# A change to a kernel

A Trainium2 kernel in raw Bass. Each change is traced through the code before it is run; then its result is given, and at the end why.

## The inputs

From the reference program:

~~~python
kernel_name = 'mk_xattn_ffn_d1_seqx_r2_4f4bd9'
~~~

The reference program's inputs, by name, type and shape:

~~~text
x: float32 [8, 512, 2048]
ctx_4096: float32 [8, 512, 2048]
L0_ffn_A_w: float32 [512, 2048]
L0_ffn_B_w: float32 [2048, 512]
L0_ffn_Wq_w: float32 [16, 2048]
L0_ffn_keys: float32 [64, 16]
~~~

## The kernel

This version passes the check below. Parts that the changes do not touch are left out, as marked.

~~~python
from contextlib import ExitStack
import numpy as np
import concourse.bass as bass
from concourse import mybir
F32 = mybir.dt.float32
F32R = mybir.dt.float32r
ALU = mybir.AluOpType
ACT = mybir.ActivationFunctionType
B, L, D = 8, 512, 2048
P = 128
CH = 512
GPB = D // CH
GROUPS = B * GPB
LT = L // P
CT = CH // P
TOPK = 12
NEG = -3.0e38
EPS = 1e-5
NFFN, EXPERTS, RANK, RDIM, TOPE = 512, 64, 8, 16, 16
SCALING = 2.0
TOKENS = B * L
TT = TOKENS // P
KD = D // P
# ... lines 24 to 29 stand in the diff
    H = L // 2
    p = np.arange(P)
    cos, sin, pi = np.cos, np.sin, np.pi
    def alt(n):
        return 1.0 - 2.0 * (n % 2)
    cyc = [2 * p, 2 * p + 1]
    neg = [8 * p + 1, 8 * p + 5]
    fwd = []
    for par in range(2):
        th = 2 * pi * np.outer(p + 0.5, cyc[par]) / L
        c, s = cos(th), sin(th)
        if par == 0:
            s[:, 0] = alt(p)
        fwd += [c, s]
    no_mean = fwd[0].copy()
    no_mean[:, 0] = 0.0
    fwd.append(no_mean)
    for par in range(2):
        near = 2 * pi * np.outer(p + 0.5, neg[par]) / (2 * L)
        far = 2 * pi * np.outer(255 - p + 0.5, neg[par]) / (2 * L)
        fwd += [(cos(near) - cos(far)) / 2, (cos(near) + cos(far)) / 2,
                (sin(near) + sin(far)) / 2, (sin(near) - sin(far)) / 2]
    t = np.arange(L) + 0.5
    ones = -np.stack([sin(2 * pi * np.outer(t, neg[par]) / (2 * L)).sum(0) for par in range(2)], 1)
    evens, odds = [], []
    for par in range(2):
        even = 2.0 * cos(2 * pi * np.outer(cyc[par], np.arange(P + 1)) / L) / L
        odd = -2.0 * sin(2 * pi * np.outer(cyc[par], np.arange(P + 1)) / L) / L
        odd[:, 0] = 0.0
        if par == 0:
            even[0] = alt(np.arange(P + 1)) / L
            odd[0] = 0.0
            even -= even[:, P:]
        evens.append(even)
        odds.append(odd)
    lags = [evens[0][:, :P], evens[1][:, :P], odds[1], odds[0][:, 1:P]]
    wts = []
    for par in range(2):
        f = cyc[par].copy()
        if par == 0:
            f[0] = H
        th = 2 * pi * np.outer(p, f) / L
        c, s = cos(th), sin(th)
        if par == 0:
            c -= 1.0
            c[0] = (cos(pi * f / 2) - 1.0) / 2
            s[0] = 0.0
# ... lines 77 to 85 left out
        c[0][0], c[1][0] = (c_at + 1.0) / 2, (c_at - 1.0) / 2
        s[0][0], s[1][0] = s_at / 2 - 0.5, s_at / 2
        wts += c + s
    def both(fn, f, length):
        return [2.0 * fn(2 * pi * np.outer(f, n + 0.5) / length) / (2 * L) for n in (p, 255 - p)]
    cyc_cos, cyc_sin = ([both(fn, cyc[par], L) for par in range(2)] for fn in (cos, sin))
    neg_cos, neg_sin = ([both(fn, neg[par], 2 * L) for par in range(2)] for fn in (cos, sin))
    for half, n in enumerate((p, 255 - p)):
        cyc_cos[0][half][0] /= 2
        cyc_sin[0][half][0] = alt(n) / (2 * L)
    back = []
    for sign, tabs in ((1, (neg_sin[0], neg_sin[1], cyc_cos[0])), (-1, (neg_cos[0], neg_cos[1], cyc_sin[0])),
                       (-1, (neg_sin[0], neg_sin[1], cyc_cos[1])), (1, (neg_cos[0], neg_cos[1], cyc_sin[1]))):
        back += [(near + sign * far) / 2 for near, far in tabs]
    def cat(ms):
        return np.ascontiguousarray(np.concatenate(ms, 1).astype(np.float32))
    return {
        "fwd": cat(fwd), "lags": cat(lags), "wts": cat(wts), "back": cat(back), "ones": cat([ones]),
        "ident": np.eye(P, dtype=np.float32),
    }
def build_program(nc, x, ctx, a_w, b_w, wq_w, keys, tables, out):
    with ExitStack() as st:
        place = [st]
        def sb(name, shape, dt=F32):
            return place[0].enter_context(nc.sbuf_tensor(name, shape, dt))
        def under(name, shape):
            with nc.sbuf_tensor(name, shape, F32) as buf:
                return buf
        def ps(name, shape):
            return place[0].enter_context(nc.psum_tensor(name, shape, F32))
        def sem(name):
            return st.enter_context(nc.semaphore(name))
        ident, pace = sb("ident", [P, P]), sb("pace", [P, 32])
        sum_x, square_x = sb("sum_x", [P, LT, GPB]), sb("square_x", [P, LT, GPB])
        total_x, near_mean = sb("total_x", [P, 3, LT]), sb("near_mean", [P, LT])
        bn_x, norm_x = sb("bn_x", [P, LT, GPB, 6]), [sb(f"norm_x{n}", [P, LT, 2]) for n in range(2)]
        rstd2, shift2 = sb("rstd2", [P, TT]), sb("shift2", [P, TT])
        early = ExitStack()
        place[0] = early
        xfs, v_cyc, v_neg = [None, None], [None, None], [None, None]
        xfs[0], half_fold, stat_in = sb("xf0", [P, 4, CH]), sb("half_fold", [P, 4, CH]), sb("stat_in", [P, LT, CH])
        xfs[1], vf = sb("xf1", [P, 4, CH]), sb("vf", [P, 4, CH])
        fwd, v_last = sb("fwd", [P, 13, P]), sb("v_last", [P, CH])
        v_cyc[0], v_neg[0] = sb("v_cyc0", [P, 6, CH]), sb("v_neg0", [P, 6, CH])
        p_f, lags = sb("p_f", [P, 4, CH]), sb("lags", [P, L])
        sb("apart", [P, CH])
        e, pick = sb("e", [P, CT, L]), sb("pick", [P, CT, L])
# ... lines 133 to 140 stand in the diff
        consts = sb("consts", [P, 1 + 2 * LT])
        top, exp_top = sb("top", [P, CT, 16]), sb("exp_top", [P, CT, TOPK])
        neg_max, exp_sum, inv_sum = sb("neg_max", [P, CT]), sb("exp_sum", [P, CT]), sb("inv_sum", [P, CT])
        evac_ps = [ps(f"evac{s}", [P, CH]) for s in range(2)]
        lag_ps = [ps(f"lag{s}", [P, L]) for s in range(2)]
        pair_ps = ps("pair", [P, 4, CH])
        early.close()
        place[0] = st
        rows = [sb(f"rows{n}", [P, D]) for n in range(2)]
        xin, cin = sb("xin", [P, D // 2]), sb("cin", [P, D // 2])
        a_in = under("a_in", [P, KD, NFFN])
        a_lo, a_hi = sb("a_lo", [P, KD, NFFN], F32R), sb("a_hi", [P, KD, NFFN], F32R)
        rows += [sb(f"rows{n}", [P, D]) for n in range(2, RING)]
        xn, xt, xt_full = sb("xn", [P, D]), sb("xt", [P, 2, KD, P], F32R), sb("xt_full", [P, 2, 4, P])
        wq, keys4, q_sb = sb("wq", [P, KD, 32]), sb("keys4", [P, EXPERTS]), sb("q_sb", [P, P])
        best, best_neg, best_exp = sb("best", [P, TOPE]), sb("best_neg", [P, 1]), sb("best_exp", [P, TOPE])
        gate_sum, gate_inv = sb("gate_sum", [P, 1]), sb("gate_inv", [P, 1])
        scores, rest = sb("scores", [P, EXPERTS]), sb("rest", [P, EXPERTS])
        score_exp, gate = sb("score_exp", [P, EXPERTS]), sb("gate", [P, EXPERTS])
        zg = sb("zg", [P, NFFN])
        zt_hi, zt_lo = sb("zt_hi", [P, KN, P], F32R), sb("zt_lo", [P, KN, P], F32R)
        b_in = under("b_in", [P, 4, KN, 512])
        b_lo, b_hi = sb("b_lo", [P, 4, KN, 512], F32R), sb("b_hi", [P, 4, KN, 512], F32R)
        tp_ps = [ps(f"tp{n}", [P, 4, P]) for n in range(2)]
        z_ps, sc_ps, zt_ps = ps("z", [P, NFFN]), ps("score_sums", [P, 512]), ps("zt", [P, KN, P])
        out_ps = [ps(f"out{n}", [P, 512]) for n in range(2)]
        tp_ps.append(ps("tp2", [P, 4, P]))
        start_loaded = [sem(f"start_loaded{n}") for n in range(GPB)]
        tables_loaded, fwd_loaded, x0_half = sem("tables_loaded"), sem("fwd_loaded"), sem("x0_half")
        stat_loaded, stat_used = sem("stat_loaded"), sem("stat_used")
        stat_summed, near_done, var_step = sem("stat_summed"), sem("near_done"), sem("var_step")
        norm_step, root_done, norm_ready = sem("norm_step"), sem("root_done"), sem("norm_ready")
        consts_set, squares_summed = sem("consts_set"), sem("squares_summed")
        x_loaded = [sem(f"x_loaded{n}") for n in range(2)]
        v_loaded, last_loaded, normed = sem("v_loaded"), sem("last_loaded"), sem("normed")
        v1_loaded = sem("v1_loaded")
        x_half, x_ready, v_half, v_ready = sem("x_half"), sem("x_ready"), sem("v_half"), sem("v_ready")
        evac_ready, evac_act, evac_dve, minus_done = sem("evac_ready"), sem("evac_act"), sem("evac_dve"), sem("minus_done")
        dc_scaled, dc_ready, dc_put = sem("dc_scaled"), sem("dc_ready"), sem("dc_put")
        w_copied, cyc_folded, edges_done = sem("w_copied"), sem("cyc_folded"), sem("edges_done")
        pair_ready, prod_ready, add_done = sem("pair_ready"), sem("prod_ready"), sem("add_done")
        lag_ready, cos_copied, lag_folded, low_copied, corr_summed = (
            sem("lag_ready"), sem("cos_copied"), sem("lag_folded"), sem("low_copied"), sem("corr_summed"))
        topk_step, exp_done, inv_done, picked = sem("topk_step"), sem("exp_done"), sem("inv_done"), sem("picked")
        weighted, w_folded, first_folded = sem("weighted"), sem("w_folded"), sem("first_folded")
        even_copied, att_done, stored = sem("even_copied"), sem("att_done"), sem("stored")
        rows_loaded = [[sem(f"rows_loaded{n}_{h}") for h in range(2)] for n in range(RING)]
# ... lines 188 to 211 left out
        def at_group(arr, k, r, off):
            q, later = quarter(r, off)
            return arr[bass.ds(k + later, 1), :, :, q * CH:(q + 1) * CH].rearrange("o p j c -> (o p) j c")
# ... lines 215 to 218 left out
        def is_step(i, n):
            return isinstance(i, int) and i == n
# ... lines 221 to 232 left out
        def prod_x(i, n):
            return n if is_step(i, 0) else 6 * i - 4 + n
        def prod_w(i, n):
            return 6 * i - 2 + n - (2 if is_step(i, GROUPS) else 0)
# ... lines 237 to 242 left out
        W_BLOCKS = (2, 3, 0, 1)
# ... lines 244 to 270 left out
        def later_tile(u):
            return not (isinstance(u, int) and u + 2 >= TT)
# ... lines 273 to 284 left out
        def _(sp):
# ... lines 286 to 289 left out
            def load_last(k, r, off):
                q, later = quarter(r, off)
                row = ctx[bass.ds(k + later, 1), LAST_ROW:LAST_ROW + 1, q * CH:(q + 1) * CH].rearrange("o p c -> (o p) c")
                sp.dma_start(v_last[:], row.broadcast_to((P, CH))).then_inc(last_loaded, 16)
            def load_stat(k, r, dst, signal):
                sp.dma_start(dst, x_t[bass.ds(k + 2, 1), :, :, r * CH:(r + 1) * CH]
                             .rearrange("o p j c -> (o p) j c")).then_inc(signal, 16)
            for q, buf in enumerate((e[:], pick[:], p_f[:], r_f[:, 4:8, :])):
# ... lines 298 to 335 left out
                    sp.dma_start(at_group(att_t, k, r, -1), att_sb[:]).then_inc(stored, 16)
            def load_part(n):
                sp.dma_start(part_of(n, a_in, b_in), a_w[n] if n < 4 else b_w[n - 4]).then_inc(part_loaded[n], 16)
            def load_rows(k, j, h):
                slot = j % RING
                sp.dma_start(rows[slot][:, HALVES[h]], at_tile(out_halves, RING * k + j)[:, HALVES[h]]).then_inc(rows_loaded[slot][h], 16)
            def load_others(k, j, h):
                t = RING * k + j
                if not (is_step(t, 0) and h == 0):
                    sp.wait_ge(c_added, 2 * t + h)
                sp.dma_start(cin[:], at_tile(out_halves, RING * k + partner(j))[:, HALVES[h]]).then_inc(cin_loaded, 16)
                if not (is_step(t, 0) and h == 0):
                    sp.wait_ge(x2_added, 2 * t + h)
                sp.dma_start(xin[:], at_tile(x_halves, t)[:, HALVES[h]]).then_inc(xin_loaded, 16)
            def store_half(u, r, h):
                sp.wait_ge(out_taken, out_at(u - 1, 2 * h + 1) + 1)
                to = at_tile(out_eighths, u - 1, 8) if h == 0 else at_tile(out_quarters, u - 1, 4)
                sp.dma_start(to[:, HALVES[h]], rows[r][:, HALVES[h]]).then_inc(out_stored, 16)
            def last_group(i):
                sp.wait_ge(stored, 16 * GPB)
                sp.wait_ge(pair_ready, pair_x(i - 1, 1) + 1)
                sp.wait_ge(stat_used, LT * (1 + GPB * (B - 1)))
                for h in range(2):
                    load_rows(0, 0, h)
                load_others(0, 0, 0)
                sp.wait_ge(v_ready, i + 1)
                for h in range(2):
                    load_rows(0, 1, h)
                sp.wait_ge(pair_ready, pair_x(i, 1) + 1)
                load_part(0)
                sp.wait_ge(evac_dve, 2 * i + 2)
                sp.wait_ge(dc_ready, i + 1)
                load_part(1)
                load_part(2)
                load_others(0, 0, 1)
                sp.wait_ge(prod_ready, prod_w(i, 3) + 1)
                sp.wait_ge(dc_put, i)
                load_part(3)
                load_others(0, 1, 0)
            def last_step(i):
                sp.wait_ge(evac_ready, evac_wt(i, 3) + 1)
                for h in range(2):
                    load_rows(0, 2, h)
                load_others(0, 1, 1)
                sp.wait_ge(prod_ready, prod_w(i, 1) + 1)
                for h in range(2):
                    load_rows(0, 3, h)
# ... lines 383 to 388 stand in the diff
                load_part(5)
                load_part(6)
                sp.wait_ge(pair_ready, pair_out(i, 1) + 1)
                load_part(7)
            steps(body)
            def tile_step(u, k, r, a, b, f):
                if later_tile(u) and not (isinstance(u, int) and u < 2):
                    sp.wait_ge(out_stored, 16 * (2 * u - 2))
                    load_rows(k, 3 + r, 1)
                if later_tile(u) and b:
                    load_others(k, 3 + r, 1)
                if later_tile(u + 1):
                    load_others(k, 4 + r, 0)
                if is_step(u, 1):
                    sp.wait_ge(stored, 16 * GROUPS)
                if b:
                    store_half(u, r, 0)
                    if later_tile(u + 1):
                        sp.wait_ge(out_stored, 16 * (2 * u - 1))
                        load_rows(k, 4 + r, 0)
                    store_half(u, r, 1)
            each_tile(sp, tile_step)
            sp.wait_ge(out_stored, 2 * 16 * TT)
        @block.tensor
        def _(pe):
            def split_mm(out, lhs_hi, lhs_lo, rhs_hi, rhs_lo, start, stop):
                nc.tensor.matmul(out, lhs_hi, rhs_hi, start=start, stop=False)
                nc.tensor.matmul(out, lhs_hi, rhs_lo, start=False, stop=False)
                return nc.tensor.matmul(out, lhs_lo, rhs_hi, start=False, stop=stop)
            def turn_tile(t, q):
                if q == 0:
                    pe.wait_ge(xn_ready, t + 1)
                n = tp_at(t, q)
                if is_step(t, 0):
                    if q >= 2:
                        pe.wait_ge(tp_lo, n - 1)
                elif q == 0:
                    pe.wait_ge(tp_lo, n)
                elif q == 3:
                    pe.wait_ge(tp_lo, n - 2)
                if is_step(t, 1) and q == 2:
                    pe.wait_ge(att_done, GROUPS)
                for m in range(4):
                    last = nc.tensor.transpose(tp_ps[bank_of(t, q)][:, m, :], xn[:, (4 * q + m) * P:(4 * q + m + 1) * P], ident[:])
                last.then_inc(tp_ready, 1)
            def queries(t, q):
                if is_step(t, 0):
# ... lines 436 to 446 left out
            def body(k, r, a, b, f, s):
# ... lines 448 to 458 left out
                def x_spectrum(n):
                    if n == 0:
                        pe.wait_ge(x_ready, i + 1)
                    if is_step(i, 1):
                        pe.wait_ge(prod_ready, prod_x(0, n) + 1)
# ... lines 464 to 493 left out
                def turn_weights():
# ... lines 495 to 500 left out
                    for l in W_ORDER:
                        if l == 1 and a:
                            pe.wait_ge(evac_act, 6 * i + 6)
                        elif l == 0 and a:
                            pe.wait_ge(prod_ready, prod_x(i, 1) + 1)
# ... lines 506 to 512 left out
                def lag_share(t, row):
                    cols = (slice(0, P), slice(3 * P + 1, L), slice(P, 2 * P), slice(2 * P, 3 * P + 1))[row]
                    return nc.tensor.matmul(lag_ps[t % 2][:, cols], p_f[:, row, t * P:(t + 1) * P], lags[:, cols],
                                            start=True, stop=True)
                def first_corr():
                    if is_step(i, 0):
                        pe.wait_ge(tables_loaded, 16 * 4)
                    pe.wait_ge(add_done, prod_x(i, 0) + 1)
# ... lines 521 to 526 left out
                    pe.wait_ge(add_done, prod_x(i, 1) + 1)
# ... lines 528 to 536 left out
                def weights_spectrum(n):
                    blk = W_BLOCKS[n]
                    if n >= 2:
                        pe.wait_ge(prod_ready, prod_w(i, n - 2) + 1)
                    elif n == 1:
                        pe.wait_ge(cyc_folded, CYC_FOLDS * i)
                    elif a:
                        pe.wait_ge(prod_ready, prod_x(i, 0) + 1)
# ... lines 545 to 548 left out
                    for part in range(2):
                        to = pair_ps[:, 2 * (n % 2) + part, :]
                        if blk < 2:
                            last = nc.tensor.matmul(to, wts[:, 2 * blk + part, :], w_cyc[:, (blk + part) % 2 * 2 + part, :],
                                                    start=True, stop=True)
                        else:
                            for h in range(2):
                                last = nc.tensor.matmul(to, wts[:, 4 * blk - 4 + 2 * part + h, :],
                                                        w_sb[:, 2 - 2 * part + h, :], start=h == 0, stop=h == 1)
                    last.then_inc(pair_ready, 1)
                def out_row(bank, n):
                    row = ((5, 7, 0), (4, 6, 1), (5, 7, 2), (4, 6, 3))[bank][n]
                    return nc.tensor.matmul(pair_ps[:, bank, :], back[:, 3 * bank + n, :], r_f[:, row, :], start=n == 0, stop=n == 2)
# ... lines 562 to 592 left out
                if b:
                    pe.wait_ge(prod_ready, prod_w(i, 2) + 1)
                    pe.wait_ge(add_done, prod_w(i, 1) + 1)
# ... lines 596 to 598 left out
                    pe.wait_ge(prod_ready, prod_w(i, 3) + 1)
# ... lines 600 to 605 left out
                    pe.wait_ge(add_done, prod_w(i, 2) + 1)
# ... lines 607 to 612 left out
                    pe.wait_ge(add_done, prod_w(i, 3) + 1)
# ... lines 614 to 672 left out
        def _(dve):
# ... lines 674 to 686 left out
            def later_sums(m):
                dve.wait_ge(stat_used, LT * (GPB * m + 1))
                dve.wait_ge(norm_ready, NORM_OPS * m)
                nc.vector.tensor_reduce(norm_x[0][:, :, 0], sum_x[:], mybir.AxisListType.X, ALU.add).then_inc(norm_step, 1)
                nc.vector.tensor_reduce(total_x[:, 0, :], square_x[:], mybir.AxisListType.X, ALU.add).then_inc(squares_summed, 1)
            def first_normalizers():
# ... lines 693 to 700 left out
                nc.vector.scalar_tensor_tensor(rstd[:], near, 1.5, root, ALU.add, ALU.mult).then_inc(norm_ready, 2)
                dve.wait_ge(norm_ready, 4)
                nc.vector.tensor_tensor(shift[:], mv[:, :, 0], rstd[:], ALU.mult).then_inc(norm_ready, 1)
            def first_fold():
                xf = xfs[0]
                for n in range(2):
                    dve.wait_ge(normed, 2 * n + 2)
                    nc.vector.tensor_tensor(half_fold[:, n, :], xf[:, 2 * n, :], xf[:, 2 * n + 1, :], ALU.add)
# ... lines 709 to 711 left out
                nc.vector.tensor_tensor(xf[:, 0:2, :], half_fold[:, 0:4:2, :], half_fold[:, 1:4:2, :], ALU.add)
                nc.vector.tensor_tensor(xf[:, 2:4, :], half_fold[:, 0:4:2, :], half_fold[:, 1:4:2, :], ALU.subtract).then_inc(x_ready, 1)
            def invert(m):
                dve.wait_ge(root_done, 3 * m + 3)
                nc.vector.reciprocal(norm_x[1][:, :, 1], norm_x[1][:, :, 1]).then_inc(norm_step, 1)
            nc.vector.memset(pace[:], 0.0)
            for q, buf in enumerate((e[:], pick[:], p_f[:], r_f[:, 4:8, :])):
                dve.wait_ge(start_loaded[q], 16)
                statistics(buf, q, 0 if q == GPB - 1 else None)
            hold(stat_used, LT)
            means(0)
            invert(0)
            first_normalizers()
            first_fold()
            mean2, root2, near2 = norm_x[0][:, 0, :], norm_x[1][:, 0, 0:1], norm_x[1][:, 0, 1:2]
            bn_x2 = bn_x[:, 0, :, :]
            def part_low(n):
                dve.wait_ge(part_hi, n + 1)
                nc.vector.tensor_tensor(part_of(n, a_lo, b_lo), part_of(n, a_in, b_in), part_of(n, a_hi, b_hi).bitcast(F32),
                                        ALU.subtract).then_inc(part_lo, 1)
            def tile_low(t, q):
                dve.wait_ge(tp_hi, tp_at(t, q) + 1)
                part = slice(4 * q, 4 * q + 4)
                nc.vector.tensor_tensor(xt[:, 1, part, :], tp_ps[bank_of(t, q)][:], xt[:, 0, part, :].bitcast(F32),
                                        ALU.subtract).then_inc(tp_lo, 1)
            def half_statistics(t, slot, h):
                dve.wait_ge(x2_added, 2 * t + h + 1)
                for q in (2 * h, 2 * h + 1):
                    nc.vector.bn_stats(bn_x2[:, q, :], rows[slot][:, q * 512:(q + 1) * 512]).then_inc(stat2_step, 1)
            def tile_mean(t):
                hold(stat2_step, 9 * t + 4)
                nc.vector.bn_aggr(mean2, bn_x2.rearrange("p g s -> p (g s)")).then_inc(stat2_step, 1)
                dve.wait_ge(stat2_step, 9 * t + 5)
                nc.vector.tensor_scalar(root2, mean2[:, 1:2], EPS, None, ALU.add).then_inc(stat2_step, 1)
            def tile_normalizer(t):
                col = bass.ds(t, 1)
                dve.wait_ge(root2_done, t + 1)
                nc.vector.reciprocal(near2, near2).then_inc(stat2_step, 1)
                dve.wait_ge(stat2_step, 9 * t + 7)
                nc.vector.tensor_tensor(root2, root2, near2, ALU.mult).then_inc(stat2_step, 1)
                dve.wait_ge(stat2_step, 9 * t + 8)
                nc.vector.scalar_tensor_tensor(root2, root2, -0.5, near2, ALU.mult, ALU.mult).then_inc(stat2_step, 1)
                dve.wait_ge(stat2_step, 9 * t + 9)
                nc.vector.scalar_tensor_tensor(rstd2[:, col], root2, 1.5, near2, ALU.add, ALU.mult).then_inc(norm2_ready, 1)
                dve.wait_ge(norm2_ready, 2 * t + 1)
                nc.vector.scalar_tensor_tensor(shift2[:, col], mean2[:, 0:1], -1.0, rstd2[:, col],
                                               ALU.mult, ALU.mult).then_inc(norm2_ready, 1)
            def body(k, r, a, b, f, s):
                i = 4 * k + 3 + r
# ... lines 761 to 769 stand in the diff
                        nc.vector.tensor_tensor(slot[:, 0:2, :], c_ps, vs[:, 0:2, :], ALU.mult)
                    if sin_plus:
                        op = nc.vector.scalar_tensor_tensor(slot[:, 2:4, :], s_ps, sin_plus, vs[:, 1:3, :], ALU.add, ALU.mult)
                    else:
                        op = nc.vector.tensor_tensor(slot[:, 2:4, :], s_ps, vs[:, 1:3, :], ALU.mult)
                    op.then_inc(prod_ready, 1)
                def evac_sin(n, i=i, cur=cur):
                    dve.wait_ge(evac_ready, evac_neg(i, 2 * n + 1) + 1)
                    if n == 0:
                        if is_step(i, 0):
                            dve.wait_ge(fwd_loaded, 32)
                        dve.wait_ge(last_loaded, 16 * (i + 1))
                    nc.vector.scalar_tensor_tensor(v_neg[cur][:, 3 * n + 1, :], v_last[:], ones[:, n:n + 1], evac_ps[1][:],
                                                   ALU.mult, ALU.add).then_inc(evac_dve, 1)
                def add_constant():
                    dve.wait_ge(dc_scaled, i + 1)
                    dve.wait_ge(prod_ready, prod_x(i, 0) + 1)
                    dc = v_cyc[cur][0:1, 0, :]
                    nc.vector.tensor_tensor(dc, dc, lag_ps[0][0:1, :], ALU.add).then_inc(dc_ready, 1)
                def sums_of(tiles):
                    for second in (0, 1):
                        for t in tiles:
                            cos_in = e[:, t, 0:2 * P].rearrange("p (s n) -> p s n", n=P)[:, :, 1:]
                            cos_ps, sin_ps = (lag_ps[t % 2][:, h * 2 * P:(h + 1) * 2 * P].rearrange("p (s n) -> p s n", n=P)[:, :, 1:]
                                              for h in range(2))
                            if not second:
                                dve.wait_ge(cos_copied, CT * i + t + 1)
                                op = nc.vector.tensor_tensor(cos_ps, cos_in, sin_ps, ALU.add)
                            else:
                                dve.wait_ge(lag_folded, corr_at(i, t, 0))
                                op = nc.vector.tensor_tensor(sin_ps, cos_in, sin_ps, ALU.subtract)
                            op.then_inc(lag_folded, 1)
                    for second in (0, 1):
                        for t in tiles:
                            high = lag_ps[t % 2][:].rearrange("p (h s n) -> p h s n", s=2, n=P)[:, :, 0, :]
                            low, total = (e[:, t, h * 2 * P:(h + 1) * 2 * P].rearrange("p (h n) -> p h n", n=P) for h in (1, 0))
                            if not second:
                                dve.wait_ge(low_copied, CT * i + t + 1)
                                op = nc.vector.tensor_tensor(total, high, low, ALU.add)
                            else:
                                dve.wait_ge(corr_summed, corr_at(i, t, 0))
                                op = nc.vector.tensor_tensor(low, high, low, ALU.subtract)
                            op.then_inc(corr_summed, 1)
                def topk(t, stage):
                    if stage == 0:
                        hold(corr_summed, corr_at(i, t, 1))
                        op = nc.vector.max(top[:, t, 0:8], e[:, t, :])
# ... lines 817 to 841 left out
                def topk_stages(pair, stages):
                    for stage in stages:
                        for t in pair:
# ... lines 845 to 855 left out
                if a:
                    for n in range(2):
# ... lines 858 to 860 left out
                        products(prod_x(i, n), n, v_cyc[cur][:, 3 * n:3 * n + 3, :])
# ... lines 862 to 876 left out
                if b:
                    dve.wait_ge(w_copied, LT * i)
                    nc.vector.tensor_tensor(w_cyc[:, 0:2, :], pair_ps[:, 2:4, :], w_sb[:, 1:4:2, :], ALU.add).then_inc(cyc_folded, 1)
# ... lines 880 to 885 left out
                if b:
                    for n in range(4):
                        blk = W_BLOCKS[n]
# ... lines 889 to 894 left out
                        vs = (v_cyc if blk < 2 else v_neg)[before][:, 3 * (blk % 2):3 * (blk % 2) + 3, :]
                        products(prod_w(i, n), n % 2, vs, 1.0 if blk == 0 else 0.0, 0.5 if blk >= 2 else 0.0)
# ... lines 897 to 926 left out
                if b:
                    dve.wait_ge(even_copied, i)
                    dve.wait_ge(pair_ready, pair_out(i, 1) + 1)
                    nc.vector.tensor_tensor(att_sb[:, 0:2, :], att_sb[:, 2:4, :], pair_ps[:, 2:4, :], ALU.add)
# ... lines 931 to 940 left out
            def tile_step(u, k, r, a, b, f):
# ... lines 942 to 968 left out
                def add_out(q):
                    if b:
                        cols = slice(q * 512, (q + 1) * 512)
                        dve.wait_ge(out_ready, out_at(u - 1, q) + 1)
                        nc.vector.scalar_tensor_tensor(rows[r][:, cols], out_ps[q % 2][:], SCALING, rows[r][:, cols],
                                                       ALU.mult, ALU.add).then_inc(out_taken, 1)
# ... lines 975 to 1016 left out
        def _(act):
# ... lines 1018 to 1052 left out
            def tile_high(t, q):
                n = tp_at(t, q)
                if not (isinstance(n, int) and n < 2):
# ... lines 1056 to 1063 left out
            def norm_tile(t, slot):
                act.wait_ge(norm2_ready, 2 * t + 2)
                col = bass.ds(t, 1)
                nc.scalar.activation(xn[:], rows[slot][:], ACT.Identity, bias=shift2[:, col],
# ... lines 1068 to 1073 left out
            def body(k, r, a, b, f, s):
                i = 4 * k + 3 + r
                cur, before = (r + 1) % 2, r % 2
                def evac_from(bank, n, dst):
                    act.wait_ge(evac_ready, n + 1)
                    nc.scalar.activation(dst, evac_ps[bank][:], ACT.Copy).then_inc(evac_act, 1)
                def minus(dst, src, n):
                    act.wait_ge(evac_act, n)
                    nc.scalar.activation(dst, src, ACT.Copy, scale=-1.0).then_inc(minus_done, 1)
# ... lines 1083 to 1114 left out
                if a:
                    if b and not is_step(i, 1):
                        act.wait_ge(prod_ready, prod_w(i - 1, 3) + 1)
# ... lines 1118 to 1170 left out
                if is_step(i, GROUPS):
                    tile_root(0)
                    act.wait_ge(prod_ready, prod_w(i - 1, 3) + 1)
# ... lines 1174 to 1177 left out
                    act.wait_ge(prod_ready, prod_w(i, 1) + 1)
# ... lines 1179 to 1182 left out
                if b:
                    act.wait_ge(add_done, prod_w(i, 2) + 1)
                    act.wait_ge(dc_ready, i)
                    nc.scalar.activation(r_f[0:1, 0, :], v_cyc[before][0:1, 0, :], ACT.Copy).then_inc(dc_put, 1)
# ... lines 1187 to 1203 left out
                if is_step(i, GROUPS):
                    act.wait_ge(prod_ready, prod_w(i, 3) + 1)
# ... lines 1206 to 1213 left out
            def tile_step(u, k, r, a, b, f):
# ... lines 1215 to 1221 left out
                if isinstance(u, int) and u < 2:
# ... lines 1223 to 1233 left out
                    if b:
                        act.wait_ge(gate_ready, u)
                    nc.scalar.activation(score_exp[:], scores[:], ACT.Exp, bias=best_neg[:]).then_inc(gate_exp, 1)
                    act.wait_ge(route_step, 5 * u + 4)
                    nc.scalar.activation(best_exp[:], best[:], ACT.Exp, bias=best_neg[:], accum_out=gate_sum[:]).then_inc(gate_exp, 1)
                if f:
                    for q in range(4):
                        if q == 0 and a:
                            act.wait_ge(z_ready, u + 1)
                        if b and q == 2:
                            exponentials()
                        tile_high(u + 1, q)
                        if not b and q == 1:
                            exponentials()
                            part_high(4)
                if not b:
                    part_high(5)
                    act.wait_ge(stored, 16 * GROUPS)
                    part_high(6)
                    part_high(7)
                if a and not f:
                    exponentials()
                if later_tile(u) and not is_step(u, 0):
                    tile_root(u + 2)
            each_tile(act, tile_step)
        @block.gpsimd
        def _(pool):
            def begin_fold_x(g):
                xf = xfs[g % 2]
                pool.wait_ge(normed, LT * g + LT)
                if isinstance(g, int) and g < 3:
                    pool.wait_ge(x_ready, g)
                else:
                    pool.wait_ge(v_ready, g)
                nc.gpsimd.tensor_tensor(half_fold[:, 0:2, :], xf[:, 0:4:2, :], xf[:, 1:4:2, :], ALU.add)
                nc.gpsimd.tensor_tensor(half_fold[:, 2:4, :], xf[:, 0:4:2, :], xf[:, 1:4:2, :], ALU.subtract).then_inc(x_half, 1)
            def end_fold_x(g):
                xf = xfs[g % 2]
                pool.wait_ge(x_half, g + 1)
                nc.gpsimd.tensor_tensor(xf[:, 0:2, :], half_fold[:, 0:4:2, :], half_fold[:, 1:4:2, :], ALU.add)
                nc.gpsimd.tensor_tensor(xf[:, 2:4, :], half_fold[:, 0:4:2, :], half_fold[:, 1:4:2, :], ALU.subtract).then_inc(x_ready, 1)
            def begin_fold_v(g):
                pool.wait_ge(v_loaded, 16 * g)
                pool.wait_ge(x_ready, g + 1)
                nc.gpsimd.tensor_tensor(half_fold[:, 0:2, :], vf[:, 0:4:2, :], vf[:, 1:4:2, :], ALU.add)
            def end_fold_v(g):
                nc.gpsimd.tensor_tensor(half_fold[:, 2:4, :], vf[:, 0:4:2, :], vf[:, 1:4:2, :], ALU.subtract).then_inc(v_half, 1)
# ... lines 1281 to 1289 stand in the diff
                up, down = lag[:, :, 0, 1:], lag[:, :, 1, 1:]
                sums, rests = (pick[:, t, h * 2 * P:(h + 1) * 2 * P].rearrange("p (s n) -> p s n", n=P)[:, :, 1:] for h in range(2))
                nc.gpsimd.tensor_tensor(sums, up, down, ALU.add).then_inc(folded_of(g, t), 1)
                nc.gpsimd.tensor_tensor(rests, up, down, ALU.subtract).then_inc(folded_of(g, t), 1)
            def fold_edges(g, t):
                both, folded = slice(t, t + 2), folded_of(g, t)
                pool.wait_ge(edges_done, W_EDGES * (CT * g + t + 2))
                near, far, rest = pick[:, both, 0:L:2 * P], pick[:, both, P:L:2 * P], e[:, both, 2 * P::-2 * P]
                nc.gpsimd.tensor_tensor(near, far, rest, ALU.add).then_inc(folded, 1)
                nc.gpsimd.tensor_tensor(far, far, rest, ALU.subtract).then_inc(folded, 1)
            def variance(m):
                mean, var = norm_x[0][:, :, 0], norm_x[0][:, :, 1]
                squares, off, off_square = (total_x[:, n, :] for n in range(3))
                done = 3 * (m - 2)
                pool.wait_ge(norm_step, NORM_STEPS * m + 1)
                nc.gpsimd.tensor_tensor(off, mean, near_mean[:], ALU.add).then_inc(var_step, 1)
                pool.wait_ge(squares_summed, m - 1)
                pool.wait_ge(var_step, done + 1)
                nc.gpsimd.tensor_tensor(squares, squares, consts[:, 1 + LT:1 + 2 * LT], ALU.mult).then_inc(var_step, 1)
                nc.gpsimd.tensor_tensor(off_square, off, off, ALU.mult).then_inc(var_step, 1)
                pool.wait_ge(var_step, done + 3)
                nc.gpsimd.tensor_tensor(var, squares, off_square, ALU.subtract).then_inc(norm_step, LT - 1)
            def normalizers(m):
                mv, y = norm_x
                near, root = y[:, :, 0], y[:, :, 1]
                ready = NORM_OPS * m
                pool.wait_ge(norm_step, NORM_STEPS * (m + 1))
                nc.gpsimd.tensor_tensor(near, near, root, ALU.mult).then_inc(norm_ready, 1)
                pool.wait_ge(norm_ready, ready + 1)
                nc.gpsimd.tensor_tensor(near, near, root, ALU.mult).then_inc(norm_ready, 1)
                pool.wait_ge(norm_ready, ready + 2)
                nc.gpsimd.tensor_tensor(near, near, consts[:, 1:1 + LT], ALU.add).then_inc(norm_ready, 1)
                pool.wait_ge(norm_ready, ready + 3)
                nc.gpsimd.tensor_tensor(rstd[:], near, root, ALU.mult).then_inc(norm_ready, 1)
                pool.wait_ge(norm_ready, ready + 4)
                nc.gpsimd.tensor_tensor(shift[:], mv[:, :, 0], rstd[:], ALU.mult).then_inc(norm_ready, 1)
            def add_half(t, k, j, h):
                slot = j % RING
                half = rows[slot][:, HALVES[h]]
                first, second, op = (half, cin[:], ALU.add if slot in (0, 3) else ALU.subtract)
                if slot == 1:
                    first, second = second, first
                pool.wait_ge(rows_loaded[slot][h], tile_count(k, j))
                pool.wait_ge(cin_loaded, 16 * (2 * t + h + 1))
                nc.gpsimd.tensor_tensor(half, first, second, op).then_inc(c_added, 1)
                pool.wait_ge(xin_loaded, 16 * (2 * t + h + 1))
                pool.wait_ge(c_added, 2 * t + h + 1)
                nc.gpsimd.tensor_tensor(half, xin[:], half, ALU.add).then_inc(x2_added, 1)
            nc.gpsimd.memset(consts[:, 0:1], -0.5 * EPS).then_inc(consts_set, 1)
            nc.gpsimd.memset(consts[:, 1:1 + LT], 1.5).then_inc(consts_set, 1)
            nc.gpsimd.memset(consts[:, 1 + LT:1 + 2 * LT], 1.0 / D).then_inc(consts_set, 1)
            pool.wait_ge(v_loaded, 16)
            first = prod[:, 1, :, :]
            nc.gpsimd.tensor_tensor(first[:, 0:2, :], vf[:, 0:4:2, :], vf[:, 1:4:2, :], ALU.add)
            nc.gpsimd.tensor_tensor(first[:, 2:4, :], vf[:, 0:4:2, :], vf[:, 1:4:2, :], ALU.subtract).then_inc(v_half, 1)
            pool.wait_ge(v_half, 1)
            nc.gpsimd.tensor_tensor(vf[:, 0:2, :], first[:, 0:4:2, :], first[:, 1:4:2, :], ALU.add)
            nc.gpsimd.tensor_tensor(vf[:, 2:4, :], first[:, 0:4:2, :], first[:, 1:4:2, :], ALU.subtract).then_inc(v_ready, 1)
            second = r_f[:, 4:8, :]
            pool.wait_ge(x_ready, 1)
            pool.wait_ge(v1_loaded, 16)
            nc.gpsimd.tensor_tensor(second[:, 0:2, :], att_sb[:, 0:4:2, :], att_sb[:, 1:4:2, :], ALU.add)
            nc.gpsimd.tensor_tensor(second[:, 2:4, :], att_sb[:, 0:4:2, :], att_sb[:, 1:4:2, :], ALU.subtract).then_inc(v_half, 1)
            def body(k, r, a, b, f, s):
                i = 4 * k + 3 + r
                if b:
                    for t in (0, 1):
                        fold_w(i - 1, t)
                if f and b and not is_step(i, 1):
                    begin_fold_x(i + 1)
                if b:
                    fold_edges(i - 1, 0)
                if s and r == 3 and k + 2 > 1:
                    variance(k + 2)
                if b:
                    for t in (2, 3):
                        fold_w(i - 1, t)
                    fold_edges(i - 1, 2)
                if is_step(i, 1):
                    begin_fold_x(i + 1)
                if is_step(i, GROUPS):
                    add_half(1, 0, 1, 0)
                if a:
# ... lines 1373 to 1379 stand in the diff
                    pool.wait_ge(v_half, 2)
                    nc.gpsimd.tensor_tensor(att_sb[:, 0:2, :], second[:, 0:4:2, :], second[:, 1:4:2, :], ALU.add)
                    nc.gpsimd.tensor_tensor(att_sb[:, 2:4, :], second[:, 0:4:2, :], second[:, 1:4:2, :], ALU.subtract).then_inc(v_ready, 1)
                if is_step(i, GROUPS - 1):
                    add_half(0, 0, 0, 0)
                if f:
                    if b:
                        end_fold_x(i + 1)
                    if not is_step(i, 0):
                        begin_fold_v(i + 1)
                if b:
                    if not is_step(i, 1):
# ... lines 1392 to 1398 stand in the diff
                if is_step(i, GROUPS - 1):
                    add_half(0, 0, 0, 1)
                if is_step(i, GROUPS):
                    add_half(1, 0, 1, 1)
                if f and not is_step(i, 0):
                    end_fold_v(i + 1)
            steps(body)
            def tile_step(u, k, r, a, b, f):
                if later_tile(u):
                    for h in range(2):
                        add_half(u + 2, k, 3 + r, h)
            each_tile(pool, tile_step)
_INS = ["x", "ctx_4096", "L0_ffn_A_w", "L0_ffn_B_w", "L0_ffn_Wq_w", "L0_ffn_keys"]
def laid_out(name, a):
    if name in _INS[:2]:
        return a[:, ROWS, :]
    if name == "L0_ffn_A_w":
        return a.reshape(NFFN, 4, 4, P).transpose(1, 3, 2, 0).reshape(4, P, D)
    if name == "L0_ffn_B_w":
        return a.reshape(4, 512, KN, P).transpose(0, 3, 2, 1).reshape(4, P, D)
    if name == "L0_ffn_Wq_w":
        wide = np.zeros((P, KD, 32), a.dtype)
        wide[:, :, :RDIM] = a.reshape(RDIM, KD, P).transpose(2, 1, 0)
        return wide.reshape(P, KD * 32)
    tall = np.zeros((4, 32, EXPERTS), a.dtype)
    tall[:, :RDIM] = a.T
    return tall.reshape(P, EXPERTS)
def kernel(**inputs):
    import numpy as _np
    import concourse.bacc as _bacc
    from concourse import mybir as _mybir
    from concourse.bass_utils import run_bass_kernel_spmd as _run
    nc = _bacc.Bacc("TRN2", target_bir_lowering=False, num_devices=1)
    arrays, args, tabs = {}, [], {}
    for name in _INS:
        a = _np.ascontiguousarray(laid_out(name, _np.asarray(inputs[name])))
        arrays[f"in_{name}_dram"] = a
        args.append(nc.dram_tensor(f"in_{name}_dram", a.shape, _mybir.dt.from_np(a.dtype), kind="ExternalInput").ap())
    for name, a in transform_tables().items():
        arrays[f"table_{name}_dram"] = a
        tabs[name] = nc.dram_tensor(f"table_{name}_dram", a.shape, _mybir.dt.float32, kind="ExternalInput").ap()
    out = nc.dram_tensor("out_0_dram", (B, L, D), _mybir.dt.float32, kind="ExternalOutput").ap()
    build_program(nc, *args, tabs, out)
    r = _run(nc, [arrays], core_ids=[0])
    return _np.ascontiguousarray(r.results[0]["out_0_dram"][:, _np.argsort(ROWS), :])
~~~

## The check

Each version is built for the chip and then run in the instruction-level simulator with its race detector on. The run must end, and the outputs must be finite and agree with the reference within bounds. A version can fail by a data race, a semaphore race, a deadlock, NaN or inf, wrong values, a read of memory that it has not written, or a refusal by the build. The simulator fills memory that was never written with NaN and refuses most reads of bytes that still belong to an earlier tile. The race detector takes semaphore waits and drains, with what follows from them, as order. Queue order serves between TensorE's matmuls and transposes, except in the row-tile case below; on another engine it does not order a compute instruction's write after an earlier compute instruction's read, whatever the distance. It also counts as data races, when nothing orders them, two engines on one PSUM bank and 32-partition quadrant, reads included; two matmuls from different row tiles of one tiling mode into one bank and quadrant; and two Pool instructions in which different Q7 cores both read or both write the same 16 partitions, the cores being counted from each operand's start partition. A wait on an engine's compute instruction covers its earlier compute instructions. Most reads of SBUF or PSUM bytes last written under another tensor's name are refused, padding included.

## Change 1, to the kernel above

~~~diff
--- before.py
+++ after.py
@@ -24,6 +24,7 @@
 KN = NFFN // P
 PARTS = 8
 RING = 4
+SLOTS = 3
 ROWS = np.concatenate([np.arange(P), 511 - np.arange(P), 255 - np.arange(P), 256 + np.arange(P)])
 LAST_ROW = P
 def transform_tables():
@@ -133,8 +134,8 @@
         v_neg[1], v_cyc[1] = sb("v_neg1", [P, 6, CH]), sb("v_cyc1", [P, 6, CH])
         w_sb, w_cyc = sb("w_sb", [P, LT, CH]), sb("w_cyc", [P, 4, CH])
         wts = sb("wts", [P, 12, P])
-        sb("apart2", [P, 20, P])
-        prod = sb("prod", [P, 2, 4, CH])
+        sb("apart2", [P, CH])
+        prod = sb("prod", [P, SLOTS, 4, CH])
         r_f, back = sb("r_f", [P, 8, CH]), sb("back", [P, 12, P])
         att_sb = sb("att_sb", [P, 4, CH])
         ones, rstd, shift = sb("ones", [P, 2]), sb("rstd", [P, LT]), sb("shift", [P, LT])
@@ -383,6 +384,7 @@
                 sp.wait_ge(pair_ready, pair_w(i, 3) + 1)
                 sp.dma_start(wq[:].rearrange("p m r -> p (m r)"), wq_w).then_inc(small_loaded, 16)
                 sp.dma_start(keys4[:], keys).then_inc(small_loaded, 16)
+                sp.wait_ge(add_done, prod_w(i, 1) + 1)
                 load_part(4)
                 load_others(0, 2, 0)
                 sp.wait_ge(add_done, prod_w(i, 3) + 1)
@@ -761,9 +763,9 @@
                 cur, before = (r + 1) % 2, r % 2
                 def products(idx, pair, vs, cos_plus=0.0, sin_plus=0.0):
                     c_ps, s_ps = (pair_ps[:, 2 * pair + part, :].unsqueeze(1).broadcast_to((P, 2, CH)) for part in range(2))
-                    slot = prod[:, pair, :, :]
-                    if not (isinstance(idx, int) and idx < 2):
-                        dve.wait_ge(add_done, idx - 1)
+                    slot = prod[:, idx % SLOTS, :, :]
+                    if idx >= SLOTS:
+                        dve.wait_ge(add_done, idx - SLOTS + 1)
                     if cos_plus:
                         nc.vector.scalar_tensor_tensor(slot[:, 0:2, :], c_ps, cos_plus, vs[:, 0:2, :], ALU.add, ALU.mult)
                     else:
@@ -1281,9 +1283,9 @@
                 pool.wait_ge(v_half, g + 1)
                 nc.gpsimd.tensor_tensor(vf[:, 0:2, :], half_fold[:, 0:4:2, :], half_fold[:, 1:4:2, :], ALU.add)
                 nc.gpsimd.tensor_tensor(vf[:, 2:4, :], half_fold[:, 0:4:2, :], half_fold[:, 1:4:2, :], ALU.subtract).then_inc(v_ready, 1)
-            def add_products(idx, slot, dst):
+            def add_products(idx, dst):
                 pool.wait_ge(prod_ready, idx + 1)
-                nc.gpsimd.tensor_tensor(dst, prod[:, slot, 0:2, :], prod[:, slot, 2:4, :], ALU.add).then_inc(add_done, 1)
+                nc.gpsimd.tensor_tensor(dst, prod[:, idx % SLOTS, 0:2, :], prod[:, idx % SLOTS, 2:4, :], ALU.add).then_inc(add_done, 1)
             def fold_w(g, t):
                 pool.wait_ge(weighted, CT * g + t + 1)
                 lag = e[:, t, :].rearrange("p (s h n) -> p s h n", h=2, n=P)
@@ -1373,7 +1375,7 @@
                     if not is_step(i, 0):
                         pool.wait_ge(lag_ready, CT * i)
                     for n in range(2):
-                        add_products(prod_x(i, n), n, p_f[:, 2 * n:2 * n + 2, :])
+                        add_products(prod_x(i, n), p_f[:, 2 * n:2 * n + 2, :])
                 if is_step(i, 0):
                     begin_fold_x(1)
                     end_fold_x(1)
@@ -1392,7 +1394,7 @@
                         pool.wait_ge(pair_ready, pair_out(i - 1, 1) + 1)
                     for n in range(4):
                         blk = W_BLOCKS[n]
-                        add_products(prod_w(i, n), n % 2, r_f[:, 2 * blk:2 * blk + 2, :])
+                        add_products(prod_w(i, n), r_f[:, 2 * blk:2 * blk + 2, :])
                         if n == 0 and s and r == 3:
                             pool.wait_ge(normed, LT * (i + 2))
                             normalizers(k + 2)
~~~

### Trace

1. The hunks in order.
- `SLOTS = 3` is new.
- `apart2` goes from `[P, 20, P]` to `[P, CH]`; `prod` goes from two slots to `SLOTS`.
- The SP queue's `last_step` gains a wait on `add_done` before `load_part(4)`.
- `products` (DVE) takes slot `idx % SLOTS` instead of `pair`. Its guard becomes `idx >= SLOTS`, its threshold `idx - SLOTS + 1`.
- `add_products` (Pool) loses its `slot` argument and reads `idx % SLOTS`.
- Two call sites drop that argument. No PSUM bank or semaphore is added.

2. Space. Old: `apart2` 20*128*4 = 10240 bytes per partition, `prod` 2*4*512*4 = 16384, total 26624. New: 2048 + 24576 = 26624. Everything from `r_f` on keeps its address, so the total does not grow.

3. Numbering of products. `prod_x(0, n)` = 0, 1. For i = 1, x gives 2, 3 and w gives 4..7. For i = 2, x gives 8, 9 and w 10..13. For i = 31, x gives 182, 183 and w 184..187. For i = 32, w gives 6*32 - 2 - 2 + n = 188..191. The count is gapless, and Pool adds x before w within a step, so `add_done` reaches idx + 1 exactly when product idx has been added. Writer and reader use the same `idx`, so they agree on the slot.

4. Reuse of a slot. Product idx overwrites the slot of idx - 3. The wait asks for `add_done` >= idx - 2, which is the count after adding idx - 3. At idx 3 it is 1 (product 0 added); at 10 it is 8 (product 7); at 191 it is 189 (product 188, slot 2, as 191 % 3 = 2). Idx 2 has no wait, and slot 2 has no earlier product. The Pool read is complete before the write, and the earlier DVE write is ordered through Pool's `prod_ready` wait. This closes.

5. First use of `prod`. Pool uses `first = prod[:, 1, :, :]` as fold scratch, and idx 1 still takes slot 1, as `pair` = 1 did. Does it meet the scratch reads? Their end increments `v_ready`; the product's wait for PE's spectrum is in lines left out, but slot and absence of an `add_done` wait are the same for idx 0 and 1 as before. Slot 2 is first written by DVE at idx 2, and the add of idx 2 waits `prod_ready` >= 3. No unwritten byte is read.

6. Weaker order for the other DVE work. Each product now knows one add fewer. Which DVE write relied on that?
- `sums_of` overwrites `e`, which Pool reads in `fold_w` and `fold_edges` of the previous group. Pool issues those folds before `prod_x(i, 0)`'s add, and PE's `first_corr` has `pe.wait_ge(add_done, prod_x(i, 0) + 1)`. DVE then waits `cos_copied`, which follows the PE lags. That chain does not use the changed wait.
- `evac_sin` writes `v_neg[cur]`, read by DVE in products w0 and w1 of the previous step. PE's `weights_spectrum(n)` waits `prod_ready` for w(n - 2), and DVE then waits for a later PE evacuation. Ordered.
- `add_constant` waits `prod_ready` itself.
- The write to `att_sb` follows `pair_out`, whose matmuls wait for the adds through `add_done`.
- After a product's read, `pair_ps` is reused by PE only after `prod_ready`, as in `pe.wait_ge(prod_ready, prod_w(i, n - 2) + 1)`. The Trainium skill's PSUM page wants different engines kept apart by bank and quadrant; these waits are unchanged.

7. Overlay by the later tensors. Offsets run from the common base after `early.close()`. Early: `xf0` to `vf` end at 40960, `fwd` 47616, `v_last` 49664, `v_cyc0` 61952, `v_neg0` 74240, `p_f` 82432, `lags` 84480, `apart` 86528, `e` and `pick` 102912, `v_neg1` and `v_cyc1` 127488, `w_sb` and `w_cyc` 143872, `wts` 150016. New `apart2` ends at 152064. Slot 0 is 152064..160256, slot 1 to 168448, slot 2 to 176640.
Late: `rows0` to `cin` end at 24576, `a_lo` 57344, `a_hi` 90112, `rows2`/`rows3` 106496, `xn` 114688, `xt` 131072, `xt_full` 135168. The small tensors and `zg`, `zt_hi`, `zt_lo` end near 145300, so `b_in` spans about 145300..178070 in four parts of 8192.

8. Part 4, about 145300..153490, now touches `wts`, `apart2` and the first part of slot 0. In the last step, idx 188..191 use slots 2, 0, 1, 2. Slot 0's last user is 189 = w1, and the new wait is `add_done` >= `prod_w(i, 1) + 1` = 190, exactly its add. `wts` is covered by the preceding `pair_w(i, 3)` wait. Part 5 reaches slots 0 and 1, part 6 slots 1 and 2, part 7 slot 2 and `r_f`; the first two follow `add_done` >= 192, and part 7 the later `pair_out` wait. Closed by the added line.

9. Can the added wait hang? Pool must reach w1's add in step 32. Its earlier `add_half(1, 0, 1, 0)` needs `load_others(0, 1, 0)`, issued in `last_group`. Its `add_half(1, 0, 1, 1)` comes after the adds and needs `load_others(0, 1, 1)`, issued before the new wait. `load_others(0, 2, 0)` serves tile 2, which Pool handles in `tile_step`. No cycle. The wider `add_done` lag only lets DVE run earlier, so it adds no cycle either.

10. Loop values. `isinstance(i, int)` and `bass.ds(k + later, 1)` indicate that k may be a runtime value in the steady state; `steps` is left out. Does `if idx >= SLOTS` still build? The passing code tests `k + 2 > 1` on the same k under `s`, so a bare comparison is already in use, and any steady-state idx is at least 14. `idx % SLOTS` then has idx = 24k + constant, and 24 is a multiple of 3, so the slot is the same on every trip. Whether the builder folds this or keeps a register index is not shown; either gives the same address, if an expression is accepted as a plain index. Other dynamic indices use `bass.ds`, so a refusal stays possible but is not shown.

11. Operands. The slots are SBUF fp32 on DVE and Pool with the same shapes as before; Pool still touches no PSUM. Instruction counts are unchanged except for the SP wait.

12. Weighing. No race, hang or stale read was found. The riskiest new access is part 4's DMA over slot 0, closed by `sp.wait_ge(add_done, prod_w(i, 1) + 1)`. The remaining doubt is a build refusal of the modulo index inside the loop. The forecast is a pass.

Verdict before the run: it passes the check (chance of passing: 76 in 100).

### Result

The version passed the check.

## Why change 1 passed

A near version failed with a data race:

~~~text
RaceCondition: Single-core race (core 0)
WRITE(b_in) without proper synchronization with prior op READ(prod) which is Pool instruction #899, but this WRITE is only synchronized with Pool instructions through #897. The current op is SDMA packets on HWDGE queue of SP (qSPDynamicHW) engines 0,1,2,3,4,5,6,7,8,9,10,11,12,13,14,15 (#185 on engine 0).
Prior Instruction I-17957 :  PL TensorTensor wait:S[prod_ready]>=190 out=[dt.float32@r_f_set+3072:[[4096, 128], [1, 1024]]] in=[dt.float32@prod_set:[[6144, 128], [1, 1024]], dt.float32@prod_set+1024:[[6144, 128], [1, 1024]]] op=AluOpType.add  update:S[add_done]++1
[cut]
~~~

From that version to this one:

~~~diff
--- before.py
+++ after.py
@@ -135,6 +135,6 @@
         w_sb, w_cyc = sb("w_sb", [P, LT, CH]), sb("w_cyc", [P, 4, CH])
         wts = sb("wts", [P, 12, P])
+        sb("apart2", [P, CH])
         prod = sb("prod", [P, SLOTS, 4, CH])
-        sb("apart2", [P, CH])
         r_f, back = sb("r_f", [P, 8, CH]), sb("back", [P, 12, P])
         att_sb = sb("att_sb", [P, 4, CH])
@@ -385,4 +385,5 @@
                 sp.dma_start(wq[:].rearrange("p m r -> p (m r)"), wq_w).then_inc(small_loaded, 16)
                 sp.dma_start(keys4[:], keys).then_inc(small_loaded, 16)
+                sp.wait_ge(add_done, prod_w(i, 1) + 1)
                 load_part(4)
                 load_others(0, 2, 0)
~~~

The place most likely to break was `load_part(4)`. By the printed allocations, counted from the bytes after the first permanent buffers, `b_in` starts near 145292, so part 4 ends near 153484 (`part_of` is left out). The kernel before the change kept `prod` at 160256, behind the 10240-byte `apart2`, out of part 4's reach. The smaller `apart2` moves `prod` to 152064, so part 4 overwrites about 1420 bytes of slot 0.

Slot 0's last reader is Pool's add of product 189, `prod_w(i, 1)` in step 32. `sp.wait_ge(add_done, prod_w(i, 1) + 1)` asks for 190, the count after that add.

The near version put `prod` directly behind `wts`, at 150016, and lacked this wait. Its message names WRITE(b_in) against a Pool read of `prod_set` offset 0, waiting `prod_ready` >= 190 and writing `r_f_set+3072`: product 189, block 3, in slot 0. The write is part 4: the loads of parts 5 to 7 follow the wait for `add_done` 192, which covers that read. The earlier `pair_ready` wait covers the product's writing, not Pool's add. The deciding rule, a DMA write needs a wait on its issuing engine covering another engine's earlier compute read of the same bytes, comes from the message. With the new order but no wait: not run, though the overlap would remain.

On a chip. No chip run of this version is shown, and a pass in the simulator leaves that open.

The trace in hindsight. Step 8 decided it: it laid the late tensors over the early ones, found part 4 in slot 0 and matched the wait of 190 to product 189's add. Recounted, its offsets, slots 2, 0, 1, 2 and the thresholds 190 and 192 hold. Step 4 closes slot reuse (threshold 189 covers product 188 before 191). Step 11 is wrong in one detail: besides the added SP wait, the new guard drops the DVE wait that product 2 had (`idx < 2` became `idx >= SLOTS`), as step 4 itself notes. This does no harm, since slot 2 has no earlier product. Steps 5, 6 and 8 lean partly on left-out lines (the spectrum wait before the first product, the cosine copies, `part_of`), and step 10 guessed at how the loop index is handled. The result settles step 10's doubt about `idx % SLOTS` and `if idx >= SLOTS` for this kernel only: its build raised no refusal, and whether a runtime index would be taken is not shown. It also settles step 9's question of a hang, in the simulator.

To carry over. When a buffer grows or a spacer shrinks in memory that later tensors reuse, recompute in bytes which incoming DMA part reaches which slot, and check that the DMA waits for that slot's last reader rather than only its writer.
